# A change to a kernel

A Trainium2 kernel in raw Bass. Each change is traced through the code before it is run; then its result is given, and at the end why.

## The inputs

From the reference program:

~~~python
kernel_name = 'mk_gnn_preln_d4_gnn_r32_c96c5f'
~~~

The reference program's inputs, by name, type and shape:

~~~text
x: float32 [3125, 64]
src: int32 [100000]
dst: int32 [100000]
edge_type_200: int32 [100000]
edge_weight: float32 [100000]
L0_gnn_emb_rel: float32 [200, 64]
L0_gnn_loop_weight: float32 [64, 64]
L0_gnn_attn_w1: float32 [192, 64]
L0_gnn_attn_w2: float32 [64, 1]
L1_gnn_W_msg: float32 [64, 64]
L1_gnn_b_msg: float32 [64]
L1_gnn_W_upd: float32 [128, 64]
L1_gnn_b_upd: float32 [64]
L3_gnn_W_att: float32 [64, 512]
L3_gnn_att_src: float32 [8, 64]
L3_gnn_att_dst: float32 [8, 64]
L3_gnn_bias_att: float32 [64]
L3_gnn_W1: float32 [64, 128]
L3_gnn_b1: float32 [128]
L3_gnn_W2: float32 [128, 64]
L3_gnn_b2: float32 [64]
L3_gnn_ln1_g: float32 [64]
L3_gnn_ln1_b: float32 [64]
L3_gnn_ln2_g: float32 [64]
L3_gnn_ln2_b: float32 [64]
~~~

## The kernel

This version passes the check below. Parts that the changes do not touch are left out, as marked.

~~~python
from contextlib import ExitStack
import concourse.bass as bass
from concourse import mybir
ALU = mybir.AluOpType
ACT = mybir.ActivationFunctionType
AX_X = mybir.AxisListType.X
F32 = mybir.dt.float32
BF16 = mybir.dt.bfloat16
I32 = mybir.dt.int32
U8 = mybir.dt.uint8
P = 128
RING = 16
HALF = RING // 2
BIG = 1.0e38
LN_EPS = 1e-5
SM_EPS = 1e-16
def free(ap, dims, offset=0):
    return bass.AP(ap.tensor, ap.offset + offset, [list(ap.ap[0]), *[list(d) for d in dims]])
# ... lines 19 to 26 left out
):
    N, D = x.shape
    E = src.shape[0]
    RELS = emb_rel.shape[0]
    H = att_src.shape[0]
    NP = 125
    NB = N // NP
    assert NB * NP == N and D == 64
    C = -(-E // (P * RING)) * RING
    EP = P * C
# ... lines 37 to 39 left out
    TILES = -(-E // P)
    K = -(-(TILES + NB - 1) // RING) * RING
    KG = -(-K // P)
    KP = KG * P
    WN = 3
    WB = -(-NP // WN)
    NW = NB * WB
    W_LAST = NP - WN
    QB = 6
    PARTS = WB // QB
    W = NP + 1
    CW = WN * NB
    HOT = QB * (W + 4 * CW)
# ... lines 53 to 60 left out
    HD = H * D
    BANK = 512
    PERB = 4
    TW16 = 16
    NW16 = -(-N // TW16)
    K16 = -(-(TILES + NW16 - 1) // 8) * 8
    G16 = -(-K16 // P)
    CH = 8
    NCH = -(-TILES // CH)
    LT = NCH * CH
    SLOTS = 30
# ... lines 72 to 76 left out
    LC = 512
    LG = 7
# ... lines 79 to 86 left out
    with ctx:
        def sb(name, shape, dt=F32):
            return ctx.enter_context(nc.sbuf_tensor(name, shape, dt))
        def sem(name):
            return ctx.enter_context(nc.semaphore(name))
        def dram(name, shape, dt=F32):
            return nc.dram_tensor(name, shape, dt).ap()
# ... lines 94 to 98 left out
        d_wgt = dram("d_wgt", (NB, P, N))
        d_h0 = dram("d_h0", (N, D))
        d_h3 = dram("d_h3", (N, D))
        d_stash = dram("d_stash", (NCH, P, CH * D))
# ... lines 103 to 111 stand in the diff
        ones = sb("ones", [P, P])
        tri = sb("tri", [NP, NP])
        iota_all = sb("iota_row", [P, max(KP, K16)])
        iota_row = iota_all[:, 0:KP]
        iota_bf = sb("iota_bf", [P, NP + 1], BF16)
        kg_i = sb("kg_i", [P, KG], I32)
        zero_bf = sb("zero_bf", [P, BANK], BF16)
# ... lines 119 to 133 left out
        watt = sb("watt", [D, HD])
# ... lines 135 to 139 left out
        BM, BU, BA, B2, G1, E1, G2, E2 = range(8)
        arena = sb("arena", [P, SLOTS * CH * D])
# ... lines 142 to 149 left out
        HT = arena[0:D, NB * D:NB * D + N].rearrange("p (b n) -> p b n", b=NB)
        at = NB * D + N
        look_t = arena[:, at:at + 4 * P].bitcast(BF16).rearrange("p (s m) -> p s m", s=2)
        CODES = 3 * LG * LC // 4
        at = 2 * CODES
# ... lines 155 to 160 left out
        T2 = over(NP, NB * D).rearrange("p (b f) -> p b f", b=NB)
        AT0 = taken[0]
        big = sb("big", [P, NB * HD])
# ... lines 164 to 168 left out
        junk = over(P, max(C, KP))
        iota_i = junk[:, 0:KP].bitcast(I32)
        notst = over(P, C + 8)
        negst = over(P, C + 8)
        cf_sum = sb("cf_sum", [2 * H, P])
        cf_max = sb("cf_max", [2 * H, P])
        cb_sum = sb("cb_sum", [H, P])
        cb_max = sb("cb_max", [H, P])
# ... lines 177 to 194 left out
        qa = sb("qa", [P, K16 * H])
# ... lines 196 to 202 left out
        s_flat = s_ring.rearrange("p s m -> p (s m)")
# ... lines 204 to 211 left out
        at = 12 * C
        w3 = big[:, at:at + 3 * C // 2].bitcast(BF16).rearrange("p (j c) -> p j c", j=3)
# ... lines 214 to 227 left out
        at = C + HOT + QB * W // 2
# ... lines 229 to 244 left out
        TW = WG * P + 8
        rank_in = big[0:NP, 9 * TW:9 * TW + NW]
# ... lines 247 to 270 left out
        at = C * NB // 2
# ... lines 272 to 283 left out
        X = sb("X", [NP, NB, D])
        Hn = sb("Hn", [NP, NB, D])
# ... lines 286 to 291 left out
        acc = big[:, 0:NB * HD]
# ... lines 293 to 298 left out
        eq_all = sb("eq16", [P, 2 * CH * TW16])
        eq16 = eq_all.rearrange("p (b s m) -> p b s m", b=2, s=CH)
        r16_f = eq_all[0:1, 0:NW16]
        TABS = 2 * G16 + 2 * KG
# ... lines 303 to 311 stand in the diff
        deg = sb("deg", [NP, NB])
        norm = sb("norm", [NP, NB])
        start_i = sb("start_i", [NP, NB], I32)
        last_i = sb("last_i", [NP, NB], I32)
# ... lines 316 to 324 stand in the diff
        names = """consts preinc pads edges_in weights_in x_in vecs_in zero_ready fills_zero wtr wtr_sb vproj
# ... lines 326 to 341 stand in the diff
        S = {n: sem(n) for n in names}
        R_UNITS = -(-KG // PERB)
        R_SB = 2 * R_UNITS
        def bank(j, parts, cols, at=0):
            return PS[0:parts, j * BANK + at:j * BANK + at + cols]
        def agg_psum():
            return free(PS[0:NP, 0:1], [[D, NB], [1, D]])
        def packed(t, w):
            return free(t[0:NP, 0, 0:1], [[w, NB], [1, w]])
        def col(buf, j, w):
            return free(buf[:, 0:1], [[w, C]], j)
# ... lines 353 to 357 left out
        def al_cols(u):
            h, half = u // 2, u % 2
            first = half * PERB * P
            n = min(PERB * P, K16 - first)
            return free(qa[:, 0:1], [[H, n]], first * H + h), n
        def stash_turns(turn, i):
            return i // 2 + 1 + turn * (NCH // 2)
# ... lines 365 to 370 stand in the diff
            return free(PS[0:NP, 0:1], [[1, NB], [BANK // 2, n], [NB, WN]], half * 3 * BANK + first * (BANK // 2) + at)
        def part_sb(blk, part, n):
# ... lines 373 to 381 left out
        def _(sp):
# ... lines 383 to 416 left out
            sp.dma_start(d_dst.rearrange("(p c) k -> p (c k)", p=P), junk[:, 0:C]).then_inc(S["dst_out"], 16)
            sp.wait_ge(S["h_ready"], 1)
            sp.dma_start(d_h0.rearrange("(b p) f -> p b f", p=NP), Hn[:]).then_inc(S["tab_out"], 16)
            def stash(turn):
                for i in range(NCH):
                    h = i % 2
                    if turn == 0 and i == 18:
# ... lines 424 to 429 stand in the diff
            for d in (d_fa0, d_fa3, d_fb3):
                flat = d.rearrange("e k -> (e k)")
                for j in range(d.shape[1]):
                    sp.dma_start(flat[j * EP:(j + 1) * EP].rearrange("(p c) -> p c", p=P), zrow[:]).then_inc(S["fills_zero"], 16)
            stash(0)
            sp.wait_ge(S["alpha_ready"], 1)
            sp.dma_start(d_al0.rearrange("(p c) k -> p (c k)", p=P), qa[:, 0:C]).then_inc(S["alpha_out"], 16)
# ... lines 437 to 440 left out
            for turn, d_blk in enumerate((d_cnt, d_wgt, d_wgt)):
# ... lines 442 to 447 left out
                with sp.Fori(0, (NB - 1) // nb - 1) as i:
                    for b in range(nb):
                        sp.wait_ge(S["blk_used"], nb * i + (n0 + b + 1))
                        sp.dma_start(wide_in[:, b, :], d_blk[bass.ds(nb * i + (b + nb), 1)].rearrange("o p m -> p (o m)")).then_inc(S[f"blk_in{b}"], 16)
                sp.wait_ge(S["blk_used"], n0 + NB - nb)
                sp.dma_start(wide_in[:, 0, :], d_blk[NB - 1]).then_inc(S["blk_in0"], 16)
            for j, v in enumerate((att_src, att_dst)):
                if j == 0:
                    sp.wait_ge(S["blk_used"], 3 * NB)
# ... lines 457 to 463 stand in the diff
        @block.gpsimd
        def _(pool):
# ... lines 466 to 502 left out
            def tiles(turn, table, first, end):
                for i in range(first, end):
                    h = i % 2
                    if turn or i >= 2:
                        pool.wait_ge(S[f"stash_out{h}"], 16 * (stash_turns(turn, i) - 1))
                    for s in range(CH):
                        pool.indirect_dma_start(ring[:, HALF * h + s, :], None, table,
                                                bass.IndirectOffsetOnAxis(ap=idx_lin[:, CH * i + s:CH * i + s + 1], axis=0)).then_inc(S[f"stash_got{h}"], 16)
            def block_rows(table, into, done):
# ... lines 512 to 534 stand in the diff
            pool.wait_ge(S["k5_ready"], 1)
            pool.wait_ge(S["dense_out"], 16)
            for g in range(DG):
                pool.indirect_dma_start(drow[:, g * 3 * P:(g + 1) * 3 * P], None, d_dense,
                                        bass.IndirectOffsetOnAxis(ap=tk5_i[:, g:g + 1], axis=0)).then_inc(S["drows_in"], 16)
# ... lines 540 to 545 left out
            pool.wait_ge(S["alpha_out"], 16)
            block_rows(d_al0, alpha0, "rows_in")
            dst_rows = d_dst.rearrange("(t e) k -> t (e k)", e=P)
            for g in range(G16):
# ... lines 550 to 577 stand in the diff
                act.wait_ge(S["ln_var"], turn + 1)
                nc.scalar.activation(st[:, 2, :], st[:, 1, :], ACT.Sqrt).then_inc(S["ln_root"], 1)
            def turned(turn):
                act.wait_ge(S["ht_psum"], turn + 1)
                for j in range(-(-NB // PERB)):
                    n = min(PERB, NB - PERB * j)
                    last = nc.scalar.activation(
                        HT[:, PERB * j:PERB * j + n, :],
                        bank(j, D, PERB * P).rearrange("p (n c) -> p n c", c=P)[:, 0:n, 0:NP], ACT.Copy)
                last.then_inc(S["ht_sb"], 1)
# ... lines 588 to 608 left out
            for g in range(LGROUPS):
                buf, done = codes[g % 2], S[f"code_in{g % 2}"]
                if g >= 2:
                    act.wait_ge(S["lk_prod"], LG * (g - 1))
                for j, q, first, n in ((0, 0, 0, NP), (1, 1, 0, TH), (2, 2, 0, 3 * NB), (3, 2, 3 * NB, 6)):
                    act.dma_start(buf[first:first + n, q, :], bass.AP(d_code.tensor, d_code.offset + j * EP + g * LG * LC, [[0, n], [1, LG * LC]])).then_inc(done, 16)
            act.wait_ge(S["lk_acc"], LCHUNKS)
            for g in range(2):
                n = min(P, LCHUNKS - P * g)
                nc.scalar.activation(score_sb[0:n, g, :], bank(5 + g, n, LC), ACT.Copy).then_inc(S["score_sb"], 1)
            act.wait_ge(S["score_sb"], 2)
# ... lines 620 to 626 stand in the diff
                act.wait_ge(S["drows_tr"], u + 1)
                n = min(PERB, 3 * DG - PERB * u) * P
                nc.scalar.activation(dcols[:, u * BANK:u * BANK + n], bank(u % 8, P, n), ACT.Copy).then_inc(S["drows_sb"], 1)
            act.wait_ge(S["kpos_sb"], 1)
# ... lines 631 to 633 left out
            def counts_part(i, c, u, p):
# ... lines 635 to 640 left out
                for q in range(2):
                    last = nc.scalar.activation(free(blk[:, 0:1], [[NP, NB], [WN, n], [1, WN]], q * N + p * QB * WN),
                                                free(PS[0:NP, 0:1], [[1, NB], [BANK // 2, n], [NB, WN]], half * 3 * BANK + q * CW), ACT.Copy)
                if n < QB:
                    last = nc.scalar.activation(free(blk[:, 0:1], [[N, 2], [NP, NB], [1, WN - 1]], NP - WN + 1),
# ... lines 646 to 720 left out
            for u in range(G16 // PERB):
                n = min(PERB * P, K16 - PERB * P * u)
                last = nc.scalar.activation(dst16[:, u * BANK:u * BANK + n], bank(u, P, n), ACT.Copy)
            last.then_inc(S["rows16_sb"], 1)
            def turned_hots(j, g):
                act.wait_ge(S["look_tr"], g + (1 + 2))
                act.wait_ge(S["look_mm"], g + 1)
                nc.scalar.activation(look_t[0:NP, j, :], bank(4 + j, NP, CB * P), ACT.Copy).then_inc(S["look_t"], 1)
# ... lines 729 to 731 left out
            act.wait_ge(S["look_sum"], LOOK_GROUPS + 1)
# ... lines 733 to 755 stand in the diff
                act.wait_ge(S["rows_tr"], R_SB + u + 1)
                to, n = al_cols(u)
# ... lines 758 to 776 stand in the diff
            root(5)
            turned(3)
            act.wait_ge(S["ff1"], 1)
            for j in range(-(-N // 500)):
                n = min(500, N - 500 * j)
                last = nc.scalar.activation(big[:, 500 * j:500 * j + n], bank(j, P, n), ACT.Relu, bias=b1_col[:, 0:1])
            last.then_inc(S["ff1_sb"], 1)
            root(6)
        @block.tensor
        def _(pe):
            def turn_nodes(turn):
                pe.wait_ge(S["h_ready"], turn + 1)
                for b in range(NB):
                    last = nc.tensor.transpose(bank(b // PERB, D, NP, (b % PERB) * P), Hn[:, b, :], ident[0:NP, 0:NP])
                last.then_inc(S["ht_psum"], 1)
                pe.wait_ge(S["ht_sb"], turn + 1)
            def turn_rows(rows, first):
                for u in range(R_UNITS):
                    for g in range(PERB * u, min(PERB * u + PERB, KG)):
                        last = nc.tensor.transpose(bank(4 + u, P, P, (g % PERB) * P), rows[:, g * P:(g + 1) * P], ident[:])
# ... lines 797 to 898 left out
            nc.tensor.transpose(bank(7, OG, P), k5[:, 5, WG:DG], ident[:]).then_inc(S["kpos_tr"], 1)
# ... lines 900 to 935 left out
            def chain(w, back=0):
                n = chains[0]
                pe.wait_ge(S["ends_ready"], n + 1)
                nc.tensor.transpose(bank(5, w, P), ends[:, 0:w], ident[:]).then_inc(S["ends_tr"], 1)
                pe.wait_ge(S["carry_in"], n + 1)
                nc.tensor.transpose(bank(6, P, w), carry_row[0:w, back:back + P], ident[0:w, 0:w]).then_inc(S["carry_tr"], 1)
                chains[0] += 1
# ... lines 943 to 984 left out
            for turn in (1, 2):
# ... lines 986 to 995 left out
                for b in range(NB):
                    last = nc.tensor.transpose(bank(0, NP, D, b * D), HT[:, b, :], ident[0:D, 0:D])
# ... lines 998 to 1027 left out
                    turn_hots(1 - j, 2 * i + (j + 1))
                    look_up(j, 2 * i + j)
# ... lines 1030 to 1044 stand in the diff
                for g in range(u % 2 * PERB, min(u % 2 * PERB + PERB, G16)):
                    n = rows16(g)
# ... lines 1047 to 1050 left out
            pe.wait_ge(S["places_ready"], 1)
            for j in range(K16 // CH):
# ... lines 1053 to 1061 left out
                if j >= SUMS:
                    pe.wait_ge(S["step_added"], j - SUMS + 1)
                nc.tensor.matmul(bank(j % SUMS, P, BANK), zero_bf[:, 0:P], zero_bf[:], start=True, stop=True)
                for s in range(CH):
                    mm = nc.tensor.matmul(PS[:, bass.ds(place[s] + j % SUMS * BANK, D)], marks[:, j % 2, s, :], arena[:, bass.ds(at[s], D)],
                                          start=False, stop=False, skip_group_check=True)
                mm.then_inc(S["step_mm"], 1)
            pe.wait_ge(S["step_added"], K16 // CH)
# ... lines 1070 to 1086 stand in the diff
                                              start=(h == 0), stop=(h == H - 1))
                    mm.then_inc(S["post_mm"], 1)
# ... lines 1089 to 1102 left out
        def _(v):
            v_ = nc.vector
            done = [0]
            def go(ins, wait=True):
                done[0] += 1
                ins.then_inc(S["dve"], 1)
                if wait:
                    v.wait_ge(S["dve"], done[0])
            def mark(name):
                v.wait_ge(S["dve"], done[0])
                v.sem_inc(S[name], 1)
            def bc(t, n):
                return free(t, [list(t.ap[1]), [0, n]])
            def vb(j):
                return free(vec[0:NP, j, 0:1], [[0, NB], [1, D]])
# ... lines 1118 to 1405 left out
            def part_hots(i, c):
# ... lines 1407 to 1412 left out
                into = free(hots[:, 0:1], [[CW * QB, 3], [QB, CW], [1, QB]], half * HOT + (W + CW) * QB)
                v_.tensor_tensor(into, hits, at_w[:, :, :, bass.ds(k, QB)], ALU.mult).then_inc(S["one_ready"], 1)
            def weights_part(i, c, u, p):
# ... lines 1416 to 1418 left out
                last = v_.tensor_tensor(part_sb(blk, p, n), part_sb(blk, p, n), part_psum(half, 0, n, 2 * CW), ALU.add)
                if n < QB:
                    last = v_.tensor_tensor(rest_sb(blk), rest_sb(blk), rest_psum(half, 2 * CW), ALU.add)
# ... lines 1422 to 1460 left out
                dense_block(i, 2)
            for p in (PARTS - 2, PARTS - 1):
# ... lines 1463 to 1490 stand in the diff
                    return bass.AP(t.tensor, t.offset + first + n - 1, [list(t.ap[0]), [-1, n]]) if back else t[:, first:first + n]
                out, fl, val = turned(out_buf, C), turned(flags[:, 0:C + 1], C, back), turned(buf, C)
                go(v_.tensor_tensor_scan(out, fl, val, neutral, *ops))
                go(v_.tensor_copy(ends[:, 0:1], out_buf[:, 0:1] if back else out_buf[:, C - 1:C]))
                n = chains[0]
                mark("ends_ready")
                v.wait_ge(S["ends_tr"], n + 1)
                rim = P if back else 0
# ... lines 1499 to 1505 left out
            def softmax0():
# ... lines 1507 to 1518 left out
                v.wait_ge(S["exp_done"], 1)
                scan_one(q, b1, notst, cf_sum, SUMOP, 0.0)
                scan_one(b1, b2, notst, cb_sum, FILLOP, 0.0, 1)
# ... lines 1522 to 1590 stand in the diff
                v.wait_ge(S["agg_mm"], k + 1)
                v_.tensor_scalar(s_ring[:, k % RING, 0:NP], iota_row[:, 0:NP], dstl[:, k:k + 1], alpha0[:, k:k + 1],
                                 ALU.is_equal, ALU.mult).then_inc(S["s_ready"], 1)
            v.wait_ge(S["agg_mm"], K + RING)
# ... lines 1595 to 1617 left out
            go(v_.tensor_tensor(T1[:], Hn[:], bc(norm[:], D), ALU.mult))
            mark("tab_ready")
            v.wait_ge(S["neigh_tr"], 1)
            go(v_.tensor_tensor(T1[:], agg_psum(), bc(norm[:], D), ALU.mult))
# ... lines 1622 to 1627 stand in the diff
            go(v_.scalar_tensor_tensor(X[:], T2[:], 1.0 / 3.0, X[:], ALU.mult, ALU.add))
            v.wait_ge(S["watt_in"], 32)
# ... lines 1630 to 1632 left out
            mark("wasd_ready")
            layer_norm(X[:], Hn[:])
            go(v_.tensor_scalar(Hn[:], Hn[:], 0.0, None, ALU.max))
# ... lines 1636 to 1642 stand in the diff
            go(v_.tensor_copy(ident_bf, ident[:]))
            go(v_.tensor_copy(src_left.rearrange("p (h g) -> p h g", h=H), free(asd[:, 0, 0:1], [[1, H], [2 * H, NB]])))
# ... lines 1645 to 1672 left out
            for j in range(2):
# ... lines 1674 to 1680 stand in the diff
            v.wait_ge(S["acc_zero"], 1)
            def step_marks(j):
                if j >= 2:
                    v.wait_ge(S["step_mm"], j - 1)
# ... lines 1685 to 1696 left out
            for j in range(K16 // CH):
# ... lines 1698 to 1700 left out
                v.wait_ge(S["step_mm"], j + 1)
                if j:
                    v.wait_ge(S["step_added"], j)
# ... lines 1704 to 1720 stand in the diff
            mark("h_ready")
            v.wait_ge(S["node_mm"], 4)
            go(v_.tensor_tensor(T2[:], agg_psum(), vb(B2), ALU.add))
# ... lines 1724 to 1748 left out
~~~

## The check

Each version is built for the chip and then run in the instruction-level simulator with its race detector on. The run must end, and the outputs must be finite and agree with the reference within bounds. A version can fail by a data race, a semaphore race, a deadlock, NaN or inf, wrong values, a read of memory that it has not written, or a refusal by the build. The simulator fills memory that was never written with NaN and refuses most reads of bytes that still belong to an earlier tile. The race detector takes semaphore waits and drains, with what follows from them, as order. Queue order serves between TensorE's matmuls and transposes, except in the row-tile case below; on another engine it does not order a compute instruction's write after an earlier compute instruction's read, whatever the distance. It also counts as data races, when nothing orders them, two engines on one PSUM bank and 32-partition quadrant, reads included; two matmuls from different row tiles of one tiling mode into one bank and quadrant; and two Pool instructions in which different Q7 cores both read or both write the same 16 partitions, the cores being counted from each operand's start partition. A wait on an engine's compute instruction covers its earlier compute instructions. Most reads of SBUF or PSUM bytes last written under another tensor's name are refused, padding included.

## Change 1, to the kernel above

~~~diff
--- before.py
+++ after.py
@@ -103,9 +103,11 @@
         d_dst = dram("d_dst", (EP, 1))
         d_start = dram("d_start", (N, 1))
         d_tab = dram("d_tab", (2 * G16 + 2 * KG, P), I32)
-        d_max3, d_sum3 = dram("d_max3", (EP, H)), dram("d_sum3", (EP, H))
+        d_sum3 = dram("d_sum3", (EP, H))
+        d_self = dram("d_self", (NW16 * TW16, H))
+        d_hT = dram("d_hT", (D, N))
         d_fa0 = dram("d_fa0", (EP, 1))
-        d_fa3, d_fb3 = dram("d_fa3", (EP, 2 * H)), dram("d_fb3", (EP, H))
+        d_fa3, d_fb3 = dram("d_fa3", (EP, H)), dram("d_fb3", (EP, H))
         d_al0, d_al3 = dram("d_al0", (EP, 1)), dram("d_al3", (EP, H))
         PS = ctx.enter_context(nc.psum_tensor("PS", [P, 8 * BANK], F32))
         ident = sb("ident", [P, P])
@@ -303,9 +305,20 @@
         tab_c = eq_all[0:TABS, 0:P].bitcast(I32)
         tab_f = sb("tab_f", [P, TABS])
         k0 = sb("k0", [P, 4, KG])
-        self_y = big[0:NP, 0:2 * HD].rearrange("p (j m) -> p j m", j=2)
         SUMS = 4
         PG = 16
+        W3 = H * C
+        C2 = C // 2
+        look_end = NB * D + N + 4 * P
+        fa_half = [arena[:, look_end:look_end + C2 * H], arena[:, AT0 + 3 * KP:AT0 + 3 * KP + C2 * H]]
+        first_m, first_neg = qa[:, W3:W3 + C], qa[:, W3 + C:W3 + 2 * C]
+        last_m, last_neg = s_flat[:, 0:C], junk[:, 0:C]
+        hT_post = qa[0:D, 0:NW16 * TW16]
+        rep_at = NW16 * TW16
+        REP = PG * TW16 * H
+        self_rep = [qa[0:D, rep_at + j * REP:rep_at + (j + 1) * REP] for j in range(2)]
+        assert W3 + 2 * C <= qa.shape[1] and rep_at + 2 * REP <= qa.shape[1] and look_end + C2 * H <= AT0
+        assert AT0 + 3 * KP >= 2 * (C + 8) + AT0 + KP and AT0 + 3 * KP + C2 * H <= SLOTS * CH * D and C <= RING * P
         NPG = -(-NW16 // PG)
         assert AT0 + 2 * PG * P <= SLOTS * CH * D
         st = sb("st", [NP, 4, NB])
@@ -316,9 +329,7 @@
         nfl = sb("nfl", [NP, 4, NB])
         asd = sb("asd", [NP, NB, 2 * H])
         nmx = sb("nmx", [NP, NB, H])
-        nfill = sb("nfill", [NP, NB, 2 * H])
         nself = sb("nself", [NP, NB, H])
-        nden = sb("nden", [NP, NB, H])
         ends = sb("ends", [P, 2 * H])
         carry_row = sb("carry_row", [2 * H, P + 1])
         carry = sb("carry", [P, 2 * H])
@@ -326,16 +337,16 @@
             h_ready ht_psum ht_sb node_mm asd_sb codes_ready codes_out cnt_ready
             rows_in rows_tr rows_sb hist_s hist_used tri_in tri_done idx_ready
             s_ready ends_ready ends_tr carry_in carry_tr chain_tr scan_ready scan_out
-            nodes_in fill_ready fill_out fill_in alpha_ready alpha_out tab_ready tab_out dve
-            ln_var ln_root x_done out_done y_bank watt_in wasd_ready ff1 ff1_sb exp_in
-            exp_done nmx_ready dense_out rank_in r5_tr k5_ready drows_in drows_tr drows_sb kpos_tr kpos_sb
+            nodes_in fill_out fill_in alpha_ready alpha_out tab_ready tab_out dve
+            ln_var ln_root x_done out_done watt_in wasd_ready ff1 ff1_sb exp_in
+            exp_done nmx_ready self_in self_out ht_out post_in post_mul dense_out rank_in r5_tr k5_ready drows_in drows_tr drows_sb kpos_tr kpos_sb
             pos_out pos_in dense_ready hot_ready one_ready part_done share0_sb share1_sb blk_out0 blk_out1
             blk_ready ov_hot ov_ready ov_mm ov_add ov_used r5_row r5_col
             blk_in0 blk_in1 blk_in2 neigh_sb neigh_tr look_hot look_tr look_t
             look_mm look_used look_sum blk_used ct_tr ct_sb ct_used
             rows_in_src srcf_ready lin_tr lin_sb dst_out start_out r16_in r16_tr k16_ready k16_tr k16_sb tab16_out
             rows16_in rows16_ready rows16_tr rows16_sb tabs_in h3_out stash_got0 stash_got1 stash_out0 stash_out1
-            places_ready chunk_in0 chunk_in1 chunk_in2 chunk_in3 acc_zero y_used marks_ready step_mm step_added
+            places_ready chunk_in0 chunk_in1 chunk_in2 chunk_in3 acc_zero marks_ready step_mm step_added
             post_tr post_sb0 post_sb1 post_mm post_out
             code_in0 code_in1 lk_ready lk_hot lk_mm lk_prod lk_acc score_sb score_out score_in
             drow0_in drow0_ready steps_in agg_mm""".split()
@@ -365,6 +376,7 @@
         def chunk_count(turn, c):
             return 16 * (c // 4 + 1 + turn * (-(-(NCH - c % 4) // 4)))
         assert NCH % 2 == 0
+        ROWS_AT, SELF_AT = 57, 70
         def of_part(i, c, m=1):
             return m * c if i is None else 2 * PARTS * m * i + m * c
         def part_psum(half, first, n, at):
@@ -424,6 +436,9 @@
                         sp.wait_ge(S["fill_out"], 16 * NB)
                         sp.wait_ge(S["codes_out"], 16 * 4)
                         sp.dma_start(fa0, d_fa0.rearrange("(p c) k -> p (c k)", p=P)).then_inc(S["fill_in"], 16)
+                    if turn == 1 and i == SELF_AT + 2:
+                        sp.wait_ge(S["nodes_in"], 16 * NB)
+                        sp.dma_start(d_self[0:N, :].rearrange("(b p) k -> p b k", p=NP), packed(nmx, H)).then_inc(S["self_out"], 16)
                     sp.wait_ge(S[f"stash_got{h}"], CH * 16 * stash_turns(turn, i))
                     sp.dma_start(d_stash[i], ring[:, HALF * h:HALF * (h + 1), :].rearrange("p s f -> p (s f)")).then_inc(S[f"stash_out{h}"], 16)
             sp.wait_ge(S["zero_ready"], 1)
@@ -457,7 +472,23 @@
                 sp.dma_start(att_b[:, j, :], rows_on_all(v, D)).then_inc(S["watt_in"], 16)
             sp.wait_ge(S["h_ready"], 3)
             sp.dma_start(d_h3.rearrange("(b p) f -> p b f", p=NP), Hn[:]).then_inc(S["h3_out"], 16)
+            sp.wait_ge(S["ht_sb"], 3)
+            sp.dma_start(d_hT, HT.rearrange("p b n -> p (b n)")).then_inc(S["ht_out"], 16)
+            pad = zero_bf[0:NW16 * TW16 - N, 0:2 * H].bitcast(F32)
+            sp.dma_start(d_self[N:NW16 * TW16, :], pad).then_inc(S["self_out"], 16)
+            sp.wait_ge(S["fill_out"], 16 * NB * 2)
+            for j in range(2):
+                sp.dma_start(fa_half[j], d_fa3.rearrange("(p c) k -> p (c k)", p=P)[:, j * C2 * H:(j + 1) * C2 * H]).then_inc(S["fill_in"], 16)
             stash(1)
+            sp.wait_ge(S["self_out"], 32)
+            sp.wait_ge(S["ht_out"], 16)
+            sp.wait_ge(S["marks_ready"], K16 // CH)
+            sp.dma_start(hT_post[:, 0:N], d_hT).then_inc(S["post_in"], 16)
+            for g in range(NPG):
+                if g >= 2:
+                    sp.wait_ge(S["post_mul"], g - 1)
+                n = (min(NW16, PG * (g + 1)) - PG * g) * TW16 * H
+                sp.dma_start(self_rep[g % 2][:, 0:n], bass.AP(d_self.tensor, d_self.offset + g * REP, [[0, D], [1, n]])).then_inc(S["post_in"], 16)
             sp.wait_ge(S["x_done"], 1)
             sp.dma_start(out.rearrange("(b p) f -> p b f", p=NP), X[:]).then_inc(S["out_done"], 16)
             sp.wait_ge(S["out_done"], 16)
@@ -512,23 +543,21 @@
                 for g in range(KG):
                     pool.indirect_dma_start(into[:, g * P:(g + 1) * P], None, table.rearrange("(t e) k -> t (e k)", e=P),
                                             bass.IndirectOffsetOnAxis(ap=tk_i[:, g:g + 1], axis=0)).then_inc(S[done], 16)
-            def from_segments(table, into, w):
-                into = packed(into, w)
+            def self_rows(table, into):
                 for b in range(NB):
                     pool.indirect_dma_start(into[:, b, :], None, table,
-                                            bass.IndirectOffsetOnAxis(ap=last_i[:, b:b + 1], axis=0),
+                                            bass.IndirectOffsetOnAxis(ap=start_i[:, b:b + 1], axis=0),
                                             bounds_check=EP - 1, oob_is_err=False).then_inc(S["nodes_in"], 16)
-            def to_segments(table, w):
-                vals = packed(nfill, w)
+            def to_starts(table, vals):
                 for b in range(NB):
                     pool.indirect_dma_start(table, bass.IndirectOffsetOnAxis(ap=start_i[:, b:b + 1], axis=0),
-                                            vals[:, b, :], None,
+                                            vals(b), None,
                                             bounds_check=EP - 1, oob_is_err=False).then_inc(S["fill_out"], 16)
             pool.wait_ge(S["lin_sb"], 1)
             pool.wait_ge(S["tab_out"], 16)
             tiles(0, d_h0, 0, 18)
             pool.wait_ge(S["idx_ready"], 1)
-            pool.wait_ge(S["fills_zero"], 16 * (1 + 2 * H + H))
+            pool.wait_ge(S["fills_zero"], 16 * (1 + 2 * H))
             for b in range(NB):
                 pool.indirect_dma_start(d_fa0, bass.IndirectOffsetOnAxis(ap=start_i[:, b:b + 1], axis=0), nfl[:, 1, b:b + 1], None,
                                         bounds_check=EP - 1, oob_is_err=False).then_inc(S["fill_out"], 16)
@@ -550,28 +579,22 @@
                 n = rows16(g)
                 pool.indirect_dma_start(dst16[0:n, g * P:(g + 1) * P], None, dst_rows,
                                         bass.IndirectOffsetOnAxis(ap=tk16_i[0:n, g:g + 1], axis=0)).then_inc(S["rows16_in"], 16)
+            pool.wait_ge(S["asd_sb"], 1)
+            to_starts(d_fa3, lambda b: asd[:, b, H:2 * H])
+            to_starts(d_fb3, lambda b: packed(nself, H)[:, b, :])
             pool.wait_ge(S["h3_out"], 16)
-            tiles(1, d_h3, 0, 42)
-            pool.wait_ge(S["nmx_ready"], 1)
-            pool.wait_ge(S["scan_out"], 16)
-            from_segments(d_max3, nmx, H)
-            tiles(1, d_h3, 42, 43)
-            pool.wait_ge(S["fill_ready"], 1)
-            to_segments(d_fa3, 2 * H)
-            tiles(1, d_h3, 43, 52)
-            pool.wait_ge(S["scan_out"], 16 * 2)
-            from_segments(d_sum3, nden, H)
-            tiles(1, d_h3, 52, 53)
-            pool.wait_ge(S["fill_ready"], 2)
-            to_segments(d_fb3, H)
-            tiles(1, d_h3, 53, 59)
+            tiles(1, d_h3, 0, ROWS_AT)
             pool.wait_ge(S["alpha_out"], 16 * 2)
             alpha_rows = d_al3.rearrange("(t e) k -> t (e k)", e=P)
             for g in range(G16):
                 n = rows16(g)
                 pool.indirect_dma_start(al_rows[0:n, g * P * H:(g + 1) * P * H], None, alpha_rows,
                                         bass.IndirectOffsetOnAxis(ap=tk16_i[0:n, g:g + 1], axis=0)).then_inc(S["rows_in"], 16)
-            tiles(1, d_h3, 59, NCH)
+            tiles(1, d_h3, ROWS_AT, SELF_AT)
+            pool.wait_ge(S["nmx_ready"], 1)
+            pool.wait_ge(S["scan_out"], 16)
+            self_rows(d_sum3, packed(nmx, H))
+            tiles(1, d_h3, SELF_AT, NCH)
         @block.scalar
         def _(act):
             def root(turn):
@@ -620,7 +643,7 @@
             for g in range(2):
                 n = min(P, LCHUNKS - P * g)
                 act.dma_start(d_score[g * P:g * P + n, :], score_sb[0:n, g, :]).then_inc(S["score_out"], 16)
-            act.wait_ge(S["fills_zero"], 16 * (1 + 2 * H + H))
+            act.wait_ge(S["fills_zero"], 16 * (1 + 2 * H))
             act.wait_ge(S["score_out"], 32)
             act.dma_start(qa[:, 0:C], d_score.rearrange("j m -> (j m)").rearrange("(p c) -> p c", p=P)).then_inc(S["score_in"], 16)
             for u in range(D_UNITS):
@@ -733,23 +756,23 @@
             act.wait_ge(S["tab16_out"], 16)
             act.dma_start(slot_at, d_tab[0:G16, :].rearrange("(o g) p -> o (g p)", o=1)[:, 0:K16]).then_inc(S["tabs_in"], 16)
             act.dma_start(win_at, d_tab[G16:2 * G16, :].rearrange("(o g) p -> o (g p)", o=1)[:, 0:K16]).then_inc(S["tabs_in"], 16)
-            w3 = H * C
+            act.wait_ge(S["fill_out"], 16 * NB * 3)
+            act.dma_start(big[:, W3:2 * W3], d_fb3.rearrange("(p c) k -> p (c k)", p=P)).then_inc(S["self_in"], 16)
+            act.wait_ge(S["exp_in"], 2)
+            nc.scalar.activation(qa[:, 0:W3], qa[:, 0:W3], ACT.Exp)
+            act.wait_ge(S["exp_in"], 3)
+            nc.scalar.activation(big[:, W3:2 * W3], big[:, W3:2 * W3], ACT.Exp).then_inc(S["exp_done"], 1)
+            act.wait_ge(S["alpha_ready"], 2)
+            act.dma_start(d_al3.rearrange("(p c) k -> p (c k)", p=P), qa[:, 0:W3]).then_inc(S["alpha_out"], 16)
             act.wait_ge(S["scan_ready"], 1)
-            act.dma_start(d_max3.rearrange("(p c) k -> p (c k)", p=P), big[:, 0:w3]).then_inc(S["scan_out"], 16)
-            act.wait_ge(S["fill_out"], 16 * NB * 2)
-            act.dma_start(big[:, 0:2 * w3], d_fa3.rearrange("(p c) k -> p (c k)", p=P)).then_inc(S["fill_in"], 16)
-            act.wait_ge(S["exp_in"], 2)
-            nc.scalar.activation(packed(nself, H), packed(nself, H), ACT.Exp)
-            nc.scalar.activation(qa[:, 0:w3], qa[:, 0:w3], ACT.Exp).then_inc(S["exp_done"], 1)
-            act.wait_ge(S["scan_ready"], 2)
-            act.dma_start(d_sum3.rearrange("(p c) k -> p (c k)", p=P), big[:, 0:w3]).then_inc(S["scan_out"], 16)
-            act.wait_ge(S["fill_out"], 16 * NB * 3)
-            act.dma_start(big[:, w3:2 * w3], d_fb3.rearrange("(p c) k -> p (c k)", p=P)).then_inc(S["fill_in"], 16)
-            act.wait_ge(S["alpha_ready"], 2)
-            act.dma_start(d_al3.rearrange("(p c) k -> p (c k)", p=P), qa[:, 0:w3]).then_inc(S["alpha_out"], 16)
-            for j in range(NB * HD // BANK):
+            act.dma_start(d_sum3.rearrange("(p c) k -> p (c k)", p=P), big[:, W3:2 * W3]).then_inc(S["scan_out"], 16)
+            for j in range(W3 // BANK):
+                nc.scalar.activation(acc[:, j * BANK:(j + 1) * BANK], zero_bf[:], ACT.Copy)
+            act.wait_ge(S["scan_out"], 16)
+            for j in range(W3 // BANK, NB * HD // BANK):
                 last = nc.scalar.activation(acc[:, j * BANK:(j + 1) * BANK], zero_bf[:], ACT.Copy)
             last.then_inc(S["acc_zero"], 1)
+            act.wait_ge(S["ht_out"], 16)
             for c in range(PREFILL):
                 reload(1, c, SLOTS, "step_mm", 0)
             for u in range(AL_UNITS):
@@ -758,19 +781,9 @@
                 nc.scalar.activation(to, bank(u % 8, P, n), ACT.Copy).then_inc(S["rows_sb"], 1)
             for c in range(PREFILL, NCH):
                 reload(1, c, SLOTS, "step_mm", c - 2)
-            for g in range(NPG):
-                act.wait_ge(S["post_tr"], g + 1)
-                if g >= 2:
-                    act.wait_ge(S["post_mm"], g - 1)
-                for j in range(2):
-                    n = min(BANK, (min(NW16, PG * (g + 1)) - PG * g) * P - j * BANK)
-                    if n > 0:
-                        at = AT0 + g % 2 * PG * P + j * BANK
-                        last = nc.scalar.activation(arena[0:D, at:at + n], bank(j, D, n), ACT.Copy)
-                last.then_inc(S["post_sb0"], 1)
-                if g:
-                    act.wait_ge(S["post_mm"], g)
-                    nc.scalar.activation(free(HT[:, 0, 0:1], [[1, PG * TW16]], PG * TW16 * (g - 1)), bank(4 + (g - 1) % 2, D, PG * TW16), ACT.Copy)
+            for g in range(NPG - 1):
+                act.wait_ge(S["post_mm"], g + 1)
+                nc.scalar.activation(free(HT[:, 0, 0:1], [[1, PG * TW16]], PG * TW16 * g), bank(4 + g % 2, D, PG * TW16), ACT.Copy).then_inc(S["post_sb0"], 1)
             n = N - PG * TW16 * (NPG - 1)
             act.wait_ge(S["post_mm"], NPG)
             nc.scalar.activation(free(HT[:, 0, 0:1], [[1, n]], PG * TW16 * (NPG - 1)), bank(4 + (NPG - 1) % 2, D, n), ACT.Copy).then_inc(S["post_out"], 1)
@@ -1030,15 +1043,9 @@
             turn_hots(1, LOOK_GROUPS - 1)
             look_up(0, LOOK_GROUPS - 2)
             look_up(1, LOOK_GROUPS - 1)
-            for w in (H, 2 * H, H):
-                chain(w)
-            for b in range(NB):
-                if b >= 4:
-                    pe.wait_ge(S["y_used"], b - 3)
-                nc.tensor.matmul(bank(b % 4, NP, HD), HT[:, b, :], watt[:], start=True, stop=True).then_inc(S["y_bank"], 1)
-            chain(H)
+            for back in (0, 0, 1, 0, 1):
+                chain(H, back)
             pe.wait_ge(S["rows_in"], 16 * (KG + G16))
-            pe.wait_ge(S["y_used"], NB)
             for u in range(AL_UNITS):
                 if u >= 8:
                     pe.wait_ge(S["rows_sb"], R_SB + u - 7)
@@ -1070,17 +1077,15 @@
             for g in range(NPG + 1):
                 if g < NPG:
                     if g:
-                        pe.wait_ge(S["post_sb0"], g)
                         pe.wait_ge(S["post_sb1"], g)
                     for w in range(PG * g, min(NW16, PG * (g + 1))):
                         tr = nc.tensor.transpose(bank(w % PG // PERB, D, P, w % PERB * P), acc[:, w * D:(w + 1) * D], ident[:])
                     tr.then_inc(S["post_tr"], 1)
                 if g:
                     n = (min(NW16, PG * g) - PG * (g - 1)) * TW16
-                    pe.wait_ge(S["post_sb0"], g)
                     pe.wait_ge(S["post_sb1"], g)
                     if g >= 3:
-                        pe.wait_ge(S["post_sb0"], g - 1)
+                        pe.wait_ge(S["post_sb0"], g - 2)
                     for h in range(H):
                         mm = nc.tensor.matmul(bank(4 + (g - 1) % 2, D, n), watt[:, h * D:(h + 1) * D],
                                               free(arena[0:D, 0:1], [[P, n // TW16], [1, TW16]], AT0 + (g - 1) % 2 * PG * P + h * TW16),
@@ -1463,28 +1468,6 @@
                 weights_part(None, PARTS * (NB - 1) + p, 0, p)
             overflow(None, NB - 1, 0)
             chains = [0]
-            def scan_all(buf, out_buf, w, flags, cf, op0, neutral):
-                same = buf is out_buf
-                for j in range(w):
-                    if same:
-                        go(v_.tensor_tensor_scan(junk[:, 0:C], flags[:, 0:C], col(buf, j, w), neutral, op0[0], op0[1]))
-                        go(v_.tensor_copy(ends[:, j:j + 1], junk[:, C - 1:C]))
-                    else:
-                        go(v_.tensor_tensor_scan(col(out_buf, j, w), flags[:, 0:C], col(buf, j, w), neutral, op0[0], op0[1]), False)
-                if not same:
-                    v.wait_ge(S["dve"], done[0])
-                    go(v_.tensor_copy(ends[:, 0:w], free(out_buf[:, 0:1], [[1, w]], (C - 1) * w)))
-                n = chains[0]
-                mark("ends_ready")
-                v.wait_ge(S["ends_tr"], n + 1)
-                go(v_.memset(carry_row[0:w, 0:1], neutral))
-                go(v_.tensor_tensor_scan(carry_row[0:w, 1:P + 1], cf[0:w, :], bank(5, w, P), neutral, op0[0], op0[1]))
-                mark("carry_in")
-                v.wait_ge(S["carry_tr"], n + 1)
-                go(v_.tensor_copy(carry[:, 0:w], bank(6, P, w)))
-                for j in range(w):
-                    go(v_.tensor_tensor_scan(col(out_buf, j, w), flags[:, 0:C], col(buf, j, w), carry[:, j:j + 1], op0[0], op0[1]), False)
-                chains[0] += 1
             MAXOP, SUMOP, FILLOP = (ALU.add, ALU.max), (ALU.mult, ALU.add), (ALU.mult, ALU.max)
             def scan_one(buf, out_buf, flags, cf, ops, neutral, back=0):
                 def turned(t, n, first=0):
@@ -1522,69 +1505,80 @@
                 go(v_.reciprocal(b0, b2))
                 go(v_.tensor_tensor(q, q, b0, ALU.mult))
                 mark("alpha_ready")
-            def self_part():
-                v.wait_ge(S["h3_out"], 16)
-                for b in range(NB):
-                    v.wait_ge(S["y_bank"], b + 1)
-                    t = self_y[:, b % 2, :]
-                    go(v_.tensor_tensor(t.rearrange("p (h f) -> p h f", h=H), bank(b % 4, NP, HD).rearrange("p (h f) -> p h f", h=H),
-                                        free(nself[:, 0, 0:1], [[1, H], [0, D]], b * H), ALU.mult))
-                    mark("y_used")
-                    go(v_.tensor_reduce(T2[:, b, :], t.rearrange("p (h f) -> p f h", h=H), AX_X, ALU.add))
-                go(v_.tensor_tensor(T2[:], T2[:], vb(BA), ALU.add))
-                go(v_.tensor_tensor(Hn[:], Hn[:], T2[:], ALU.add))
             def step_targets():
                 v.wait_ge(S["drow0_in"], 16 * KG)
                 for g in range(KG):
                     go(v_.tensor_scalar(dstl[:, g * P:(g + 1) * P], dstl[:, g * P:(g + 1) * P], k0[:, 3, g:g + 1], None, ALU.subtract))
                 mark("drow0_ready")
-            def softmax3(nh, slope):
-                w = nh * C
-                q = qa[:, 0:w]
-                q3 = q.rearrange("p (c k) -> p c k", k=nh)
-                fa = big[:, 0:2 * w].rearrange("p (c k) -> p c k", k=2 * nh)
-                fb, sm = big[:, w:2 * w], big[:, 0:w]
-                mx, den, fill, me = packed(nmx, nh), packed(nden, nh), packed(nfill, 2 * nh), packed(nself, nh)
-                go(v_.memset(nmx[:], -BIG))
-                go(v_.memset(nden[:], 0.0))
-                mark("nmx_ready")
-                scan_all(q, sm, nh, negst, cf_max, MAXOP, -BIG)
-                mark("scan_ready")
-                v.wait_ge(S["nodes_in"], 16 * NB)
-                a_s, a_d = asd[:, :, 0:H], asd[:, :, H:2 * H]
-                go(v_.tensor_copy(fill[:, :, 0:nh], a_d))
-                go(v_.tensor_tensor(mx, mx, a_s, ALU.max))
-                go(v_.tensor_tensor(me, a_s, a_d, ALU.add))
-                go(v_.scalar_tensor_tensor(me, me, slope, me, ALU.mult, ALU.max))
-                go(v_.tensor_tensor(mx, mx, fill[:, :, 0:nh], ALU.add))
-                go(v_.scalar_tensor_tensor(fill[:, :, nh:2 * nh], mx, slope, mx, ALU.mult, ALU.max))
-                go(v_.tensor_tensor(me, me, fill[:, :, nh:2 * nh], ALU.subtract))
-                mark("fill_ready")
-                v.wait_ge(S["fill_in"], 16 * 2)
-                fbuf = big[:, 0:2 * w]
-                scan_all(fbuf, fbuf, 2 * nh, notst, cf_sum, SUMOP, 0.0)
+            def masks():
+                for m, flags, back in ((first_m, notst[:, 0:C], 0), (last_m, notst[:, 1:C + 1], 1)):
+                    go(v_.memset(m, 0.0))
+                    at = heads(m, 0, 1, back)
+                    go(v_.tensor_tensor_scan(at, heads(flags, 0, 1, back), at, 1.0, *FILLOP))
+                go(v_.tensor_scalar(first_neg, first_m, 1.0, BIG, ALU.subtract, ALU.mult))
+                go(v_.tensor_scalar(last_neg, last_m, 1.0, BIG, ALU.subtract, ALU.mult))
+            def heads(t, j, w, back):
+                if back:
+                    return bass.AP(t.tensor, t.offset + j + (C - 1) * w, [list(t.ap[0]), [-w, C]])
+                return free(t[:, 0:1], [[w, C]], j)
+            def row_carry(buf, cf, ops, neutral, back, meanwhile=None):
                 v.wait_ge(S["dve"], done[0])
-                go(v_.tensor_tensor(q3, q3, fa[:, :, 0:nh], ALU.add))
+                go(v_.tensor_copy(ends[:, 0:H], free(buf[:, 0:1], [[1, H]], 0 if back else (C - 1) * H)))
+                n = chains[0]
+                mark("ends_ready")
+                if meanwhile:
+                    go(meanwhile())
+                v.wait_ge(S["ends_tr"], n + 1)
+                rim = P if back else 0
+                go(v_.memset(carry_row[0:H, rim:rim + 1], neutral))
+                def turned(t, first=0):
+                    return bass.AP(t.tensor, t.offset + first + P - 1, [list(t.ap[0]), [-1, P]]) if back else t[:, first:first + P]
+                go(v_.tensor_tensor_scan(turned(carry_row[0:H, :], 1 - back), turned(cf[0:H, :]), turned(bank(5, H, P)), neutral, *ops))
+                mark("carry_in")
+                v.wait_ge(S["carry_tr"], n + 1)
+                go(v_.tensor_copy(carry[:, 0:H], bank(6, P, H)))
+                chains[0] += 1
+            def scan_heads(buf, flags, cf, ops, neutral, mask, fix, back=0):
+                for j in range(H):
+                    at = heads(buf, j, H, back)
+                    go(v_.tensor_tensor_scan(at, heads(flags, 0, 1, back), at, neutral, *ops), False)
+                row_carry(buf, cf, ops, neutral, back)
+                for j in range(H):
+                    go(v_.scalar_tensor_tensor(col(buf, j, H), mask, carry[:, j:j + 1], col(buf, j, H), *fix), False)
+                v.wait_ge(S["dve"], done[0])
+            def softmax3(slope):
+                q, sm, own = qa[:, 0:W3], big[:, 0:W3], big[:, W3:2 * W3]
+                v.wait_ge(S["fill_in"], 16 * 3)
+                for h in range(2):
+                    for j in range(H):
+                        go(v_.tensor_tensor_scan(free(sm[:, 0:1], [[H, C2]], h * C2 * H + j), notst[:, h * C2:(h + 1) * C2], free(fa_half[h][:, 0:1], [[H, C2]], j),
+                                                 sm[:, (C2 - 1) * H + j:(C2 - 1) * H + j + 1] if h else 0.0, *SUMOP), False)
+                    v.wait_ge(S["dve"], done[0])
+                row_carry(sm, cf_sum, SUMOP, 0.0, 0, lambda: v_.tensor_tensor(q, q, sm, ALU.add))
+                for j in range(H):
+                    go(v_.scalar_tensor_tensor(col(q, j, H), first_m, carry[:, j:j + 1], col(q, j, H), ALU.mult, ALU.add), False)
+                v.wait_ge(S["self_in"], 16)
+                go(v_.scalar_tensor_tensor(own.rearrange("p (c k) -> p c k", k=H), free(notst[:, 0:1], [[1, C], [0, H]]), -BIG,
+                                           own.rearrange("p (c k) -> p c k", k=H), ALU.mult, ALU.add))
                 go(v_.scalar_tensor_tensor(q, q, slope, q, ALU.mult, ALU.max))
-                go(v_.tensor_tensor(q3, q3, fa[:, :, nh:2 * nh], ALU.subtract))
-                go(v_.tensor_scalar(q, q, 0.0, None, ALU.min))
+                go(v_.tensor_tensor(sm, q, own, ALU.max))
+                scan_heads(sm, negst[:, 0:C], cf_max, MAXOP, -BIG, first_neg, MAXOP)
+                scan_heads(sm, negst[:, 1:C + 1], cb_max, MAXOP, -BIG, last_neg, MAXOP, 1)
+                go(v_.tensor_tensor(q, q, sm, ALU.subtract))
+                mark("exp_in")
+                go(v_.tensor_tensor(own, own, sm, ALU.subtract))
+                go(v_.tensor_scalar(own, own, -200.0, None, ALU.max))
                 mark("exp_in")
                 v.wait_ge(S["exp_done"], 2)
-                scan_all(q, sm, nh, notst, cf_sum, SUMOP, 0.0)
+                go(v_.tensor_tensor(sm, q, own, ALU.add))
+                scan_heads(sm, notst[:, 0:C], cf_sum, SUMOP, 0.0, first_m, SUMOP)
+                scan_heads(sm, notst[:, 1:C + 1], cb_sum, FILLOP, 0.0, last_m, FILLOP, 1)
+                go(v_.tensor_scalar(sm, sm, SM_EPS, float(H), ALU.add, ALU.mult))
+                go(v_.reciprocal(sm, sm))
+                go(v_.tensor_tensor(q, q, sm, ALU.mult))
+                mark("alpha_ready")
+                go(v_.tensor_tensor(own, own, sm, ALU.mult))
                 mark("scan_ready")
-                v.wait_ge(S["nodes_in"], 16 * NB * 2)
-                pack_b = packed(nfill, nh)
-                go(v_.tensor_tensor(den, den, me, ALU.add))
-                go(v_.tensor_scalar(den, den, SM_EPS, float(nh), ALU.add, ALU.mult))
-                go(v_.reciprocal(pack_b, den))
-                go(v_.tensor_tensor(me, me, pack_b, ALU.mult))
-                mark("fill_ready")
-                self_part()
-                v.wait_ge(S["fill_in"], 16 * 3)
-                scan_all(fb, fb, nh, notst, cf_sum, SUMOP, 0.0)
-                v.wait_ge(S["dve"], done[0])
-                go(v_.tensor_tensor(q, q, fb, ALU.mult))
-                mark("alpha_ready")
             softmax0()
             v.wait_ge(S["rows_sb"], R_SB)
             for k in range(K):
@@ -1622,6 +1616,7 @@
             go(v_.tensor_tensor(T2[:], Hn[:], T1[:], ALU.add))
             go(v_.tensor_tensor(T1[:], T1[:], bc(norm[:], D), ALU.mult))
             mark("tab_ready")
+            masks()
             v.wait_ge(S["neigh_tr"], 2)
             go(v_.tensor_tensor(T1[:], agg_psum(), bc(norm[:], D), ALU.mult))
             go(v_.tensor_tensor(T2[:], T2[:], T1[:], ALU.add))
@@ -1636,7 +1631,11 @@
             mark("h_ready")
             v.wait_ge(S["node_mm"], 3)
             go(v_.tensor_copy(asd[:], bank(7, NP, 2 * H * NB).rearrange("p (b k) -> p b k", b=NB)))
+            go(v_.tensor_tensor(packed(nself, H), asd[:, :, 0:H], asd[:, :, H:2 * H], ALU.add))
+            go(v_.scalar_tensor_tensor(packed(nself, H), packed(nself, H), 0.2, packed(nself, H), ALU.mult, ALU.max))
             mark("asd_sb")
+            go(v_.memset(nmx[:], 1.0 / H))
+            mark("nmx_ready")
             go(v_.tensor_tensor(hot_hi.rearrange("p (c k) -> p c k", k=NB), free(iota_bf[:, 0:1], [[0, C], [1, NB]]),
                                 free(hi_b[:, 0:1], [[1, C], [0, NB]]), ALU.is_equal))
             go(v_.tensor_copy(iota_look.rearrange("p (c s) -> p c s", s=CB), free(iota_row[:, 0:1], [[1, W], [0, CB]])))
@@ -1674,7 +1673,7 @@
                 pick(j, LOOK_GROUPS - 2 + j)
                 sum_up(LOOK_GROUPS - 2 + j)
             v.wait_ge(S["look_sum"], LOOK_GROUPS + 1)
-            softmax3(H, 0.2)
+            softmax3(0.2)
             v.wait_ge(S["rows_sb"], R_SB + AL_UNITS)
             v.wait_ge(S["rows16_sb"], 1)
             v.wait_ge(S["tabs_in"], 32)
@@ -1704,17 +1703,21 @@
                 v_.tensor_tensor(acc[:, bass.ds(base, BANK)], acc[:, bass.ds(base, BANK)], bank(j % SUMS, P, BANK), ALU.add).then_inc(S["step_added"], 1)
             v.wait_ge(S["step_added"], K16 // CH)
             for g in range(NPG):
-                v.wait_ge(S["post_tr"], g + 1)
+                nw = min(NW16, PG * (g + 1)) - PG * g
+                sums_t = arena[0:D, AT0 + g % 2 * PG * P:AT0 + g % 2 * PG * P + nw * P]
+                v.wait_ge(S["post_in"], 16 * (g + 2))
                 if g >= 2:
                     v.wait_ge(S["post_mm"], g - 1)
-                for j in range(2, 4):
-                    n = min(BANK, (min(NW16, PG * (g + 1)) - PG * g) * P - j * BANK)
-                    if n > 0:
-                        at = AT0 + g % 2 * PG * P + j * BANK
-                        go(v_.tensor_copy(arena[0:D, at:at + n], bank(j, D, n)))
+                go(v_.tensor_tensor(sums_t.rearrange("p (w h t) -> p w h t", w=nw, h=H),
+                                    free(self_rep[g % 2][:, 0:1], [[TW16 * H, nw], [1, H], [H, TW16]]),
+                                    free(hT_post[:, 0:1], [[TW16, nw], [0, H], [1, TW16]], PG * TW16 * g), ALU.mult))
+                mark("post_mul")
+                v.wait_ge(S["post_tr"], g + 1)
+                go(v_.tensor_tensor(sums_t, sums_t, PS[0:D, 0:nw * P], ALU.add))
                 mark("post_sb1")
             v.wait_ge(S["neigh_tr"], 3)
             go(v_.tensor_tensor(T2[:], Hn[:], agg_psum(), ALU.add))
+            go(v_.tensor_tensor(T2[:], T2[:], vb(BA), ALU.add))
             layer_norm(T2[:], Hn[:])
             go(v_.tensor_tensor(Hn[:], Hn[:], vb(G1), ALU.mult))
             go(v_.tensor_tensor(Hn[:], Hn[:], vb(E1), ALU.add))
~~~

### Trace

1. Hunks in order.
   - DRAM: `d_max3` goes; `d_self` and `d_hT` are new; `d_fa3` narrows to H columns.
   - Views: `self_y` goes. `W3`, `C2`, `fa_half` (arena), `first_m`/`first_neg`, `hT_post` and `self_rep` (qa), `last_m` (s_flat) and `last_neg` (junk) are new.
   - `nfill` and `nden` go.
   - Semaphores: `fill_ready`, `y_bank`, `y_used` go; `self_in`, `self_out`, `ht_out`, `post_in`, `post_mul` come.
   - SP: stores `d_hT` and the `d_self` pad, loads two `fa_half` pieces, stores `d_self` inside `stash(1)`, and after it loads `hT_post` and `self_rep`.
   - Pool: `to_starts` twice, `self_rows` once, and the tile ranges are re-cut.
   - Scalar: `self_in` load, two Exps, split zeroing of `acc`, shorter post loop.
   - Tensor: five `chain(H, back)`; the y matmuls go; post waits change.
   - Vector: `masks`, `row_carry`, `scan_heads`, new `softmax3`, new post loop.

2. `fills_zero`. SP writes `d_fa0` (1 piece), `d_fa3` (H) and `d_fb3` (H), so the total is 16·(1+2H). Pool and Scalar both wait for exactly that. The count closes.

3. Shapes. The product in the post loop is `"p (w h t)"` with h=H over nw·128 columns, against inputs `[nw],[H],[TW16]`, so H·16=128 and H=8. `self_rep` is read at w·128 + t·8 + h, and `d_self` is row-major (node, head), so the layout agrees. `PS[0:D, 0:nw*P]` is at most 2048 columns, banks 0 to 3, and is the only PSUM input of that add, so the operand is legal for VectorE.

4. `self_in` load into `big[:, W3:2*W3]`. Is `big` still in use by the look-up? Scalar passes `act.wait_ge(S["look_sum"], LOOK_GROUPS + 1)` earlier on its stream. It also waits `fill_out` ≥ 16·NB·3, which is every increment that semaphore ever gets, so both scatters have landed. That closes.

5. Zeroing of `acc`. The first loop, j below W3//BANK, touches only columns below W3. Those are `sm`, whose last reader precedes `mark("scan_ready")`, on which Scalar has waited. The store reads from W3 upward, and the second loop starts only after `act.wait_ge(S["scan_out"], 16)`. The piece straddling W3 falls in the second loop.

6. Softmax signals. Vector marks `exp_in` as 2 and 3, and Scalar's Exps wait 2 and 3. Only the second Exp increments `exp_done` to 2, and a wait on it covers the earlier Exp. `alpha_ready` 2 precedes `scan_ready` 1 on Vector, and Scalar waits in that order. The five `row_carry` calls (sum; max forward and back; sum forward and back) match `(0, 0, 1, 0, 1)`: `back` shifts `carry_row` by one on both sides.

7. Values. `first_neg` is 0 or −1e38. Carry plus mask is at worst −2e38, finite in fp32. Masked `own` is clamped at −200 before Exp. Nodes whose start is out of bounds keep `nmx` = 1/H, which is the self weight alone. No NaN source shows.

8. Deadlock around `SELF_AT`. Pool issues tiles to 69, waits `nmx_ready` and `scan_out`, gathers, then issues tiles 70 and up. SP stores stashes 70 and 71, then at i=72 waits `nodes_in`, which Pool has issued by then. `scan_out` needs the `fa_half` loads, which SP issued before `stash(1)`. The chain runs forward.

9. `fill_out`, partial wait. Pool issues without any wait between:
   `to_starts(d_fa3, lambda b: asd[:, b, H:2 * H])`
   `to_starts(d_fb3, lambda b: packed(nself, H)[:, b, :])`.
   Each adds 16·NB to the same semaphore. It holds 16·NB from `d_fa0`, so with both in flight it climbs from 16·NB toward 48·NB. SP runs `sp.wait_ge(S["fill_out"], 16 * NB * 2)` and then reads `d_fa3`. Can `d_fb3` increments meet that wait? Every DMA posts up to 16 separate +1s from engines that finish independently. The Trainium skill's DMA page says two DMAs in flight on one semaphore let a wait pass before the first has landed, and that completion is not FIFO per issuing engine. After `asd_sb` nothing holds `d_fb3` back: its source `nself` is ready before that mark. In the old code `to_segments(d_fb3, H)` followed `fill_ready` 2, itself behind the `fill_in` load that followed the 2·NB wait. That order went with the removed lines.

10. Does something else order the `d_fa3` read after its scatters? Ahead of the read SP has `h_ready` 3, a `d_h3` store, `ht_sb` 3, a `d_hT` store and a pad store. None waits on the scatters. The only guard is the ambiguous count, so a late row of `d_fa3` could be read as its zero fill. The earlier wait at 16·NB in `stash(0)` stays clean, since `asd_sb` comes only after `fa0` has been consumed.

11. `post_in`, same question. SP issues `hT_post`, then `self_rep` g=0, then g=1, with no wait among them; only g≥2 waits `post_mul`. Up to 48 can thus be pending. Vector at g=0 waits `16 * (g + 2)` = 32, which needs hT and rep 0, yet 16 from rep 1 can stand in for either. At g=1 it waits 48 while rep 2 may be in flight after `post_mul` 1: a second mixed wait. At the last g the count equals the total and is sound. The visible code elsewhere gives in-flight slots their own semaphores, such as `code_in0`/`code_in1` and `blk_in0` to `blk_in2`.

12. Rest of the post loop. `self_rep` reuse at g=2 waits `post_mul` 1, the read of g=0. `sums_t` reuse waits `post_mm` g−1. Tensor reuses bank 4+(g−1)%2 after `post_sb0` ≥ g−2, Scalar's evacuation of the group two before. Transposes of g+1 wait `post_sb1`. `hT_post` columns past N hold earlier finite `qa` data and multiply zeros from the pad; those results are not copied out. These close.

13. Remaining: the `masks` targets in `junk` and `s_flat` and the arena ranges of `fa_half` depend on lines left out (`over`, look-up buffers), so the verdict does not rest on them. The asserts bound the ranges.

14. Weighing. Steps 9 and 11 are structural on every schedule: a threshold below the total while later increments to the same semaphore are already unordered in flight. The `fill_out` wait is met first, before `stash(1)`; `post_in` follows near the end. Values would likely be right on a benign schedule, so the forecast is a report from the detector about the semaphore. The remaining doubt is whether it takes DMAs of one queue as ordered.

Verdict before the run: it fails with a semaphore race (chance of passing: 21 in 100).

### Result

The version failed with a semaphore race.

~~~text
SemaphoreRace: SP (I-470) waits for semaphore $137 fill_out >= 800, which can be met by Pool (I-3398) (incremented it to 416), Pool (I-3401) (incremented it to 432), Pool (I-3404) (incremented it to 448), Pool (I-3407) (incremented it to 464), Pool (I-3410) (incremented it to 480), Pool (I-3413) (incremented it to 496), Pool (I-3416) (incremented it to 512), Pool (I-3419) (incremented it to 528), Pool (I-3422) (incremented it to 544), Pool (I-3425) (incremented it to 560), Pool (I-3428) (incremented it to 576), Pool (I-3431) (incremented it to 592), Pool (I-3434) (incremented it to 608), Pool (I-3437) (incremented it to 624), Pool (I-3440) (incremented it to 640), Pool (I-3443) (incremented it to 656), Pool (I-3446) (incremented it to 672), Pool (I-3449) (incremented it to 688), Pool (I-3452) (incremented it to 704), Pool (I-3455) (incremented it to 720), Pool (I-3458) (incremented it to
~~~

## Trying a fix

Step 9 found this. `SP (I-470)` is its doubled `fill_out` wait: 800 = 16·25·2, with 400 from `d_fa0`. The cut list climbs from 416. `d_fb3`'s increments need an order behind `d_fa3`'s. Step 11's `post_in` has the same slip. Waits at the issuers cure both without new semaphores.

~~~diff
--- before.py
+++ after.py
@@ -488,4 +488,6 @@
                 if g >= 2:
                     sp.wait_ge(S["post_mul"], g - 1)
+                if g:
+                    sp.wait_ge(S["post_in"], 16 * (g + 1))
                 n = (min(NW16, PG * (g + 1)) - PG * g) * TW16 * H
                 sp.dma_start(self_rep[g % 2][:, 0:n], bass.AP(d_self.tensor, d_self.offset + g * REP, [[0, D], [1, n]])).then_inc(S["post_in"], 16)
@@ -582,4 +584,5 @@
             pool.wait_ge(S["asd_sb"], 1)
             to_starts(d_fa3, lambda b: asd[:, b, H:2 * H])
+            pool.wait_ge(S["fill_out"], 16 * NB * 2)
             to_starts(d_fb3, lambda b: packed(nself, H)[:, b, :])
             pool.wait_ge(S["h3_out"], 16)
~~~

Every `d_fb3` increment now follows the 800 that SP counts, and every `self_rep` load from g=1 follows the 16·(g+1) that Vector counts for the previous group. Both new waits need only DMAs already issued, so no cycle appears. No name or buffer is added. The risk is a second fault hidden so far: overlaps of `fa_half`, `last_m` or `last_neg` with buffers of left-out lines, or a value error in the new softmax. Chance of passing: 77 in 100.

The patched version passed the check.

The pass confirms that the waits added on Pool and SP leave no mixed count that the check reports; the patched version was not run on a chip. The patch cures the `fill_out` fault. The `post_in` hunk was not tested alone. Given up are the overlap of the `d_fa3` scatters with those of `d_fb3`, and that of each `self_rep` load from g=1 on with the loads before it; the load for g=0 still overlaps that of `hT_post`. The forecast's open risks in left-out lines did not show.

## Why change 1 failed

A wait for a count of DMAs still in flight is safe only against increments ordered after it, or after the increments that it counted; the message reports the wait where neither held. Its printed part stops within `d_fa3`'s own increments, which end at 800; that `d_fb3`'s are the ones not counted is read from the code, and the passing patch, which orders them behind 800, bears it out. The Trainium skill's DMA page gives the mechanism: DMAs in flight on one semaphore finish independently. In the earlier kernel `fill_ready` 2 held `to_segments(d_fb3, H)` back until the `d_fa3` load had been consumed.

A chip is exposed too: by that page a late row of `d_fa3` could be read as its zero fill (not run).

The trace in hindsight. The forecast was right. Step 9 decided it.

One detail is wrong in step 6: "sum forward and back". The backward scan there runs `FILLOP`, a fill by max; the order 0, 0, 1, 0, 1 stands.

Step 11's second fault is real in the code: the wait on `post_in` at 32 mixes three loads and the one at 48 mixes four, and each later wait but the last is mixed in the same way. The message does not report it, and no run tested it alone. The patched version orders each later load behind the count that Vector needs.

Step 13 left the `over` ranges open because the lines are left out. The pass settles them for the simulator only. Step 14's doubt is settled by the failing run's message: issue on one queue did not make the count safe for the detector.

To carry over. When a handshake between two groups of DMAs that share a semaphore is removed, compare each wait with the total that the semaphore can reach before the wait passes, increments already landed included; where the threshold is below that total, give the groups their own semaphores, or hold the later group until the counted increments have arrived or the wait has passed.
